# A change to a kernel

A Trainium2 kernel in raw Bass. Each change is traced through the code before it is run; then its result is given, and at the end why.

## The inputs

From the reference program:

~~~python
kernel_name = 'mk_macaron_d2_jaxref_r8_a1f1e8'
~~~

The reference program's inputs, by name, type and shape:

~~~text
L0_attn_x: float32 [4, 1024, 128]
L0_attn_Wq: float32 [128, 128]
L0_attn_Wk: float32 [128, 128]
L0_attn_Wv: float32 [128, 128]
L0_attn_Wo: float32 [128, 128]
L0_ffn_Wr: float32 [128, 4]
L0_ffn_br: float32 [4]
L0_ffn_We1: float32 [4, 128, 512]
L0_ffn_be1: float32 [4, 512]
L0_ffn_We2: float32 [4, 512, 128]
L0_ffn_be2: float32 [4, 128]
L1_attn_Wq: float32 [128, 128]
L1_attn_bq: float32 [128]
L1_attn_Wk: float32 [128, 128]
L1_attn_bk: float32 [128]
L1_attn_Wv: float32 [128, 128]
L1_attn_bv: float32 [128]
L1_attn_Wo: float32 [128, 128]
L1_attn_bo: float32 [128]
L1_attn_beta: float32 [16]
L1_attn_t: float32 [16]
L1_attn_ln_w: float32 [128]
L1_attn_ln_b: float32 [128]
L1_ffn_w_gate: float32 [128, 8]
L1_ffn_w_g: float32 [8, 128, 176]
L1_ffn_w_u: float32 [8, 128, 176]
L1_ffn_w_d: float32 [8, 176, 128]
~~~

## The kernel

This version passes the check below. Parts that the changes do not touch are left out, as marked.

~~~python
from contextlib import ExitStack
import numpy as np
import concourse.bass as bass
from concourse import mybir
F32 = mybir.dt.float32
BF16 = mybir.dt.bfloat16
I32 = mybir.dt.int32
ALU = mybir.AluOpType
ACT = mybir.ActivationFunctionType
AX = mybir.AxisListType
P = 128
B, T, D = 4, 1024, 128
H, DH = 16, 8
TOK = B * T
NT = TOK // P
TT = T // P
HEADS = B * H
CH = 512
# ... lines 19 to 27 left out
RING = 4
SIGN_OFF = 0x7FFFFFFF
class Chain:
    def __init__(self, eng, sem, base=0):
        self.eng, self.sem, self.n = eng, sem, base
# ... lines 33 to 36 left out
class Mem:
    def __init__(self, nc, ctx, tag):
        self.nc, self.ctx, self.tag, self.sems = nc, ctx, tag, []
    def sb(self, name, shape, dt=F32):
        return self.ctx.enter_context(self.nc.sbuf_tensor(f"{self.tag}_{name}", shape, dt))
    def ps(self, name, shape, dt=F32):
        return self.ctx.enter_context(self.nc.psum_tensor(f"{self.tag}_{name}", shape, dt))
    def sem(self, name):
        self.sems.append(self.ctx.enter_context(self.nc.semaphore(f"{self.tag}_{name}")))
        return self.sems[-1]
    def clear_sems(self):
# ... lines 48 to 50 left out
        with self.nc.Block() as block:
            @block.gpsimd
            def _(pool):
                for a, b in zip(starts, ends):
                    self.nc.gpsimd.sem_clear(range(a, b))
def ln_transposed(nc, tag, X, XNT, ident, add_to_x=False):
    with ExitStack() as ctx:
# ... lines 58 to 65 left out
        pt = m.ps("pt", [P, 2, CH])
        stats_done, mv_done, ve_ready, lnv, rs_ready = (m.sem(x) for x in ("stats", "mvs", "ve", "lnv", "rsr"))
        dve_chain, xn_ready, turned, evacuated = (m.sem(x) for x in ("chain", "xnr", "turned", "evac"))
        x_added = m.sem("xadd")
        with nc.Block() as block:
            @block.vector
            def _(dve):
# ... lines 73 to 95 left out
            if add_to_x:
                @block.gpsimd
                def _(pool):
# ... lines 99 to 106 left out
            def _(act):
# ... lines 108 to 118 left out
            def _(pe):
                with pe.Fori(0, NT // 8) as i:
                    for g in range(2):
                        pe.wait_ge(xn_ready, 8 * i + 4 * g + 4)
                        pe.wait_ge(evacuated, 2 * i)
                        for q in range(4):
                            last = nc.tensor.transpose(pt[:, g, q * P:(q + 1) * P], xn[:, g, q, :], ident[:])
# ... lines 126 to 133 left out
def ffn0(nc, tag, X, XNT, ident, rank, w):
    with ExitStack() as ctx:
# ... lines 136 to 143 left out
        top = m.sb("top", [P, NT])
# ... lines 145 to 151 left out
        loaded, routed, chain, mask_ready = (m.sem(x) for x in ("loaded", "routed", "chain", "mask"))
        h_done, relu_done, y_done, added = (m.sem(x) for x in ("h", "relu", "y", "added"))
        with nc.Block() as block:
            @block.sync
            def _(sp):
# ... lines 157 to 163 left out
            def _(pe):
                pe.wait_ge(loaded, 96)
                for k in range(NT):
                    last = nc.tensor.matmul(psr[:, k, :], XNT[:, k * P:(k + 1) * P], wr[:], start=True, stop=True)
# ... lines 168 to 174 left out
                def output(c, e):
                    s = E0 * c + e
                    pe.wait_ge(relu_done, FT0 * s + FT0)
                    if e >= 2:
                        pe.wait_ge(added, 4 * (s - 1))
                    elif not isinstance(c, int):
                        pe.wait_ge(added, 4 * (s - 1))
                    for q in range(4):
                        for j in range(FT0):
                            last = nc.tensor.matmul(psy[:, e % 2, q, :], hid[:, e % 2, j, q * P:(q + 1) * P],
                                                    w2[:, e * FT0 + j, :], start=(j == 0), stop=(j == FT0 - 1))
                    last.then_inc(y_done, 1)
# ... lines 187 to 196 left out
            def _(act):
# ... lines 198 to 213 left out
            def _(dve):
# ... lines 215 to 237 left out
def ffn1(nc, tag, X, XNT, ident, rank, w):
    with ExitStack() as ctx:
# ... lines 240 to 247 left out
        top = m.sb("top", [P, NT])
# ... lines 249 to 257 left out
        identb = m.sb("identb", [P, P], BF16)
# ... lines 259 to 265 left out
        loaded, ident_ready, routed, chain, e2 = (m.sem(x) for x in ("loaded", "identb", "routed", "chain", "e2"))
# ... lines 267 to 269 left out
        with nc.Block() as block:
            @block.sync
            def _(sp):
# ... lines 273 to 278 left out
            def _(pool):
                nc.gpsimd.memset(gate3[:], 0.0).then_inc(cleared, 1)
            @block.tensor
            def _(pe):
                pe.wait_ge(loaded, 80)
                pr_out = psg[:, 0, 0:NT * E1].rearrange("p (k e) -> p k e", e=E1)
                for k in range(NT):
                    last = nc.tensor.matmul(pr_out[:, k, :], XNT[:, k * P:(k + 1) * P], wgate[:],
# ... lines 287 to 290 left out
                for c in range(NCH):
# ... lines 292 to 294 left out
                    for q in range(4):
                        last = nc.tensor.transpose(out[0:96, q * P:(q + 1) * P], gate3[:, 4 * c + q, :], identb[:])
# ... lines 297 to 313 left out
                def output(c, first):
                    pe.wait_ge(hid_done, KT1 * c + KT1)
                    if not first:
                        pe.wait_ge(added, 4 * c)
                    for q in range(4):
                        for k in range(KT1):
                            last = nc.tensor.matmul(psy[:, 0, q, :], hid[:, k, q * P:(q + 1) * P], wd[:, k, :],
                                                    start=(k == 0), stop=(k == KT1 - 1))
                    last.then_inc(y_done, 1)
# ... lines 323 to 328 left out
            def _(act):
# ... lines 330 to 347 left out
            def _(dve):
                nc.vector.tensor_copy(identb[:], ident[:]).then_inc(ident_ready, 1)
                dve.wait_ge(routed, 1)
                link = Chain(dve, chain)
                link(nc.vector.tensor_copy(score[:], psg[:, 0, 0:NT * E1].rearrange("p (k e) -> p k e", e=E1)))
                first_argmax(link, nc, one1, score, top, pref, eq, rank, E1)
                link(nc.vector.scalar_tensor_tensor(rest[:], one1[:], -3.0e38, score[:], ALU.mult, ALU.add))
                first_argmax(link, nc, one2, rest, top2, pref, eq, rank, E1)
                nc.vector.tensor_tensor(pr[:, 0, :], top2[:], top[:], ALU.subtract).then_inc(e2, 1)
# ... lines 357 to 398 left out
def project(nc, tag, XNT, V, qd, kd, w, biased, ones):
    with ExitStack() as ctx:
# ... lines 401 to 406 left out
        parts = m.sb("parts", [P, 2, SPLIT, CH], BF16)
        r1 = m.sb("r1", [P, 2, CH])
        psq = m.ps("psq", [P, 2, CH])
        psv = m.ps("psv", [P, 4, D])
        loaded, q_done, hi_done, r1_done, mid_done, lo_done = (
            m.sem(x) for x in ("loaded", "qd", "hi", "r1", "mid", "lo"))
        stored = [m.sem("stored_q"), m.sem("stored_k")]
        v_done, v_out, ones_set = m.sem("vd"), m.sem("vo"), m.sem("ones")
        loads = 6 if biased else 3
        with nc.Block() as block:
            @block.sync
            def _(sp):
# ... lines 419 to 425 left out
                with sp.Fori(0, B) as b:
                    for half in range(2):
                        for n, dst in enumerate((qd, kd)):
                            sp.wait_ge(lo_done, 4 * b + 2 * half + n + 1)
                            for s in range(SPLIT):
                                sp.dma_start(dst[s, bass.ds(b * H, H), :, half * CH:(half + 1) * CH],
# ... lines 432 to 436 left out
            def _(pe):
                pe.wait_ge(loaded, 16 * loads)
                def chunk(c, first):
                    for n, wT in enumerate((wqT, wkT)):
                        if not first:
                            pe.wait_ge(r1_done, 2 * c - 1 + n)
                        nc.tensor.matmul(psq[:, n, :], wT[:], XNT[:, bass.ds(c * CH, CH)], start=True, stop=True)\
# ... lines 444 to 447 left out
                for c in range(NCH):
                    if c:
                        pe.wait_ge(v_out, 4 * c)
                    for q in range(4):
                        last = nc.tensor.matmul(psv[:, q, :], XNT[:, (4 * c + q) * P:(4 * c + q + 1) * P], wvT[:],
                                                start=True, stop=True)
                    last.then_inc(v_done, 1)
            @block.scalar
            def _(act):
# ... lines 457 to 470 left out
            def _(dve):
# ... lines 472 to 486 left out
                for c in range(NCH):
                    dve.wait_ge(v_done, c + 1)
                    for q in range(4):
                        b, t = c // 2, (4 * c + q) % TT
# ... lines 491 to 498 left out
def project_out(nc, tag, X, F, ident, w, normed):
    with ExitStack() as ctx:
# ... lines 501 to 513 left out
        ptr = m.ps("ptr", [P, 2, CH])
        psy = m.ps("psy", [P, 2, CH])
        loaded, turned, copied, y_done, added, chain, ve_ready, lnv, st, ag, p1, p2 = (
            m.sem(x) for x in ("loaded", "turned", "copied", "yd", "added", "chain", "ve", "lnv", "st", "ag", "p1", "p2"))
        loads = 4 if normed else 1
        with nc.Block() as block:
            @block.sync
            def _(sp):
# ... lines 522 to 527 left out
            def _(pe):
                pe.wait_ge(loaded, 16 * loads)
                def turn(k):
                    if k >= 2:
                        pe.wait_ge(copied, k - 1)
                    nc.tensor.transpose(ptr[:, k % 2, 0:P], F[k], ident[:]).then_inc(turned, 1)
# ... lines 534 to 543 left out
            def _(act):
# ... lines 545 to 549 left out
                if normed:
# ... lines 551 to 553 left out
                    nc.scalar.activation(rs[:], rs[:], ACT.Exp, scale=-0.5).then_inc(lnv, 1)
            @block.vector
            def _(dve):
# ... lines 557 to 566 left out
                with dve.Fori(0, NT) as i:
                    nc.vector.bn_stats(stats[:, i, :], y[:, i, :]).then_inc(st, 1)
                dve.wait_ge(st, NT)
                for i in range(NT):
                    nc.vector.bn_aggr(mv[:, i, :], stats[:, i, :]).then_inc(ag, 1)
                dve.wait_ge(ag, NT)
                nc.vector.tensor_scalar(ve[:], mv[:, :, 1], LN_EPS, None, ALU.add).then_inc(ve_ready, 1)
                dve.wait_ge(ve_ready, 1)
                dve.wait_ge(lnv, 2)
                link = Chain(dve, chain)
                link(nc.vector.tensor_tensor(t1[:], rs[:], rs[:], ALU.mult))
                link(nc.vector.tensor_tensor(t2[:], t1[:], ve[:], ALU.mult))
                link(nc.vector.tensor_scalar(t1[:], t2[:], -0.5, 1.5, ALU.mult, ALU.add))
                link(nc.vector.tensor_tensor(t2[:], rs[:], t1[:], ALU.mult))
                with dve.Fori(0, NT) as k:
                    nc.vector.tensor_scalar(y[:, k, :], y[:, k, :], mv[:, k, 0:1], t2[:, bass.ds(k, 1)],
                                            ALU.subtract, ALU.mult).then_inc(p1, 1)
                dve.wait_ge(p1, NT)
                lwb = lw[:].unsqueeze(1).broadcast_to([P, NT, D])
                lbb = lb[:].unsqueeze(1).broadcast_to([P, NT, D])
                link(nc.vector.tensor_tensor(y[:], y[:], lwb, ALU.mult))
                link(nc.vector.tensor_tensor(X[:], X[:], lbb, ALU.add))
                link(nc.vector.tensor_tensor(X[:], X[:], y[:], ALU.add))
        m.clear_sems()
def load_stacks(eng, Q, K, qd, kd, g, sem):
    for i in range(SPLIT):
        rows = slice(i * SPLIT * DH, (i + 1) * SPLIT * DH)
        eng.dma_start(Q[rows, :], qd[:, g]).then_inc(sem, 16)
        eng.dma_start(K[rows, :], kd[i, g].unsqueeze(0).broadcast_to([SPLIT, DH, T])).then_inc(sem, 16)
STACK_DMAS = 2 * SPLIT
def clear_stacks(eng, Qs, Ks, sem):
    n = 0
    for Q in Qs:
        eng.memset(Q[64:96, :], 0.0).then_inc(sem, 1)
        eng.memset(Q[96:128, :], 0.0).then_inc(sem, 1)
        n += 2
    for K in Ks:
        eng.memset(K[64:96, :], 0.0).then_inc(sem, 1)
        eng.memset(K[96:128, :], 1.0).then_inc(sem, 1)
        n += 2
    return n
def attend_causal(nc, tag, V, F, qd, kd, ident, masks):
    SLOTS = HEADS // 2
# ... lines 610 to 616 stand in the diff
        K = [m.sb(f"K{r}", [P, T], BF16) for r in range(2 * RING)]
        mask_nm = m.sb("mask_nm", [P, P], BF16)
# ... lines 619 to 625 stand in the diff
        rows = m.sb("rows", [2 * SPLIT * TT, P], BF16)
# ... lines 627 to 633 stand in the diff
            m.sem(x) for x in ("loaded", "identb", "cleared", "vhc", "negc"))
        stack_in = [m.sem(f"stack{r}") for r in range(RING)]
# ... lines 636 to 649 stand in the diff
            with eng.Fori(1, SLOTS // UNROLL) as it:
                for j in range(UNROLL):
                    body(it, j)
            for j in range(LT + 1):
                body(SLOTS // UNROLL, j)
        with nc.Block() as block:
            @block.gpsimd
            def _(pool):
                pool.wait_ge(cleared, clear_stacks(nc.gpsimd, Q, K, cleared))
                nc.gpsimd.memset(Vh[:], 0.0).then_inc(vh_cleared, 1)
                pool.wait_ge(vh_cleared, 1)
                def body(it, j):
                    s = at(it, j, LT)
                    if s is None:
                        return
                    if not (isinstance(s, int) and s < 2):
                        pool.wait_ge(pv_done, TT * (s - 1))
                    for u in range(2):
                        nc.gpsimd.tensor_copy(Vh[:, (j - LT) % 2, u, :, 0:DH + 1], V[:, 2 * s + u, :, :])\
                            .then_inc(vh_ready, 1)
                slots(pool, body)
            @block.sync
            def _(sp):
                sp.dma_start(mask_nm[:], masks[0]).then_inc(loaded, 16)
                sp.dma_start(mask_mn[:], masks[1]).then_inc(loaded, 16)
# ... lines 675 to 681 stand in the diff
                    sp.wait_ge(rows_sb, s + 1)
                    for u in range(2):
                        n = SPLIT * TT
                        sp.dma_start(Q[2 * r + u][ONES_ROW:ONES_ROW + SPLIT, :].rearrange("s (t n) -> s t n", n=P),
                                     rows[u * n:(u + 1) * n, :])\
                            .then_inc(rows_in[r], 16)
                load(0, 0, False)
                load(1, 1, False)
                for j in range(UNROLL):
                    load(j + 2, (j + 2) % RING, j + 2 >= RING)
                    send_rows(j, j)
                with sp.Fori(1, SLOTS // UNROLL - 1) as it:
                    for j in range(UNROLL):
                        load(UNROLL * it + j + 2, (j + 2) % RING, True)
                        send_rows(UNROLL * it + j, j)
                for j in range(UNROLL):
                    s = SLOTS - UNROLL + j
                    if s + 2 < SLOTS:
                        load(s + 2, (j + 2) % RING, True)
                    send_rows(s, j)
            @block.tensor
# ... lines 703 to 764 stand in the diff
                    if not (isinstance(s, int) and s < LT + 1):
                        pe.wait_ge(f_done, 2 * (s - LT))
                    nc.tensor.transpose(ptr[:].bitcast(BF16)[:, 0:P], neg[:], identb[:]).then_inc(rows_turned, 1)
                def turn_out(s, rows_before):
                    pe.wait_ge(o_sb, s + 1)
                    if rows_before is not None:
                        pe.wait_ge(rows_sb, rows_before + 1)
                    else:
                        pe.wait_ge(rows_sb, SLOTS)
                        pe.wait_ge(f_done, 2 * s)
                    for c in range(4):
                        last = nc.tensor.transpose(ptr[:, c * P:(c + 1) * P], osb[:, c * P:(c + 1) * P], ident[:])
                    last.then_inc(o_turned, 1)
                def body(it, j):
                    sm, sr, st, so = at(it, j, 0), at(it, j, 1), at(it, j, LT), at(it, j, LT + 1)
                    if sm is not None:
                        pe.wait_ge(stack_in[j % RING], PAIR_LOADS * (it + 1))
# ... lines 782 to 811 stand in the diff
                        act.wait_ge(o_turned, s)
# ... lines 813 to 822 stand in the diff
            def _(dve):
                nc.vector.tensor_copy(identb[:], ident[:]).then_inc(identb_ready, 1)
# ... lines 825 to 846 stand in the diff
                    if n == 0:
                        dve.wait_ge(o_turned, s + 1)
                        if not (isinstance(s, int) and s < 1):
                            dve.wait_ge(f_done, 2 * s)
                        nc.vector.reciprocal(rz[:], o[:, :, :, DH]).then_inc(rz_done, 1)
                    else:
# ... lines 853 to 881 stand in the diff
    SLOTS = HEADS * TT // 2
    PER = TT // 2
    UNROLL = PER * RING
    LS, LT, LE, LP = 4, 6, 6, 7
    SC = DH ** -0.5
    EDGE = 8
    CUT = 25 * T // 32
    with ExitStack() as ctx:
        m = Mem(nc, ctx, tag)
        Q = [m.sb(f"Q{r}", [P, T], BF16) for r in range(RING)]
        K = [m.sb(f"K{r}", [P, T], BF16) for r in range(RING)]
        identb = m.sb("identb", [P, P], BF16)
        Vh = m.sb("Vh", [P, 2, TT, 32])
        parh = m.sb("parh", [P, RING, 2])
        mx = m.sb("mx", [P, 2, TT])
        rem = m.sb("rem", [P, TT])
        neg3 = m.sb("neg3", [P, SPLIT, TT], BF16)
        rows = m.sb("rows", [SPLIT * TT, P], BF16)
        pt = [m.sb(f"pt{r}", [P, 2, T]) for r in range(4)]
        sg = [m.sb(f"sg{r}", [P, 2, T]) for r in range(4)]
        shifted = m.sb("shifted", [P, 2, CUT])
        osb = m.sb("osb", [P, CH])
        rz = m.sb("rz", [P, 4, 4])
        fw = m.sb("fw", [P, 4, 4, DH])
        pm = m.ps("pm", [P, T])
        pa = m.ps("pa", [P, T])
        pb = m.ps("pb", [P, T])
        po = m.ps("po", [P, CH])
        ptr = m.ps("ptr", [P, CH])
        identb_ready, cleared, vh_cleared = (m.sem(x) for x in ("identb", "cleared", "vhc"))
        stack_in = [m.sem(f"stack{r}") for r in range(RING)]
        rows_in = [m.sem(f"rowsin{r}") for r in range(RING)]
        max_mm, max_red, parts_ready, rows_turned, rows_sb, chain = (
            m.sem(x) for x in ("maxmm", "maxred", "parts", "rturned", "rsb", "chain"))
        abs_mm, abs_done, shift_done, sq_pool, sq_dve, ln_done, sig_done = (
            m.sem(x) for x in ("absmm", "abs", "shift", "sqp", "sqd", "ln", "sig"))
        tau_mm, tau_exp, vh_ready, par_ready, pv_done, o_sb, o_turned, f_done, rz_done, weighed = (
            m.sem(x) for x in ("taumm", "tauexp", "vh", "par", "pv", "osb", "oturned", "fd", "rz", "weighed"))
        HEAD_LOADS = 16 * STACK_DMAS
        def at(it, j, lag):
            s = UNROLL * it + (j - lag)
            return None if isinstance(s, int) and not 0 <= s < SLOTS else s
        def head(it, j, lag):
            return RING * it + (j - lag) // PER
        def slots(eng, body):
            for j in range(UNROLL):
                body(0, j)
            with eng.Fori(1, SLOTS // UNROLL) as it:
                for j in range(UNROLL):
                    body(it, j)
            for j in range(LP + 2):
                body(SLOTS // UNROLL, j)
        def some(x, least=1):
            return not (isinstance(x, int) and x < least)
        with nc.Block() as block:
            @block.gpsimd
            def _(pool):
                pool.wait_ge(cleared, clear_stacks(nc.gpsimd, Q, K, cleared))
                nc.gpsimd.memset(Vh[:], 0.0).then_inc(vh_cleared, 1)
                pool.wait_ge(vh_cleared, 1)
                def body(it, j):
                    s = at(it, j, LS)
                    if s is None:
                        return
                    h = head(it, j, LS)
                    if (j - LS) % PER == 0:
                        if some(h, 2):
                            pool.wait_ge(pv_done, PER * (h - 1))
                        nc.gpsimd.tensor_copy(parh[:, ((j - LS) // PER) % RING, :], par[:, h, :])\
                            .then_inc(par_ready, 1)
                        nc.gpsimd.tensor_copy(Vh[:, ((j - LS) // PER) % 2, :, 0:DH + 1], V[:, h, :, :])\
                            .then_inc(vh_ready, 1)
# ... lines 954 to 968 left out
            def _(sp):
                sp.wait_ge(cleared, 4 * RING)
                def load(h, r, wait):
                    if wait:
                        sp.wait_ge(tau_mm, TT * (h - RING) + TT)
                    load_stacks(sp, Q[r], K[r], qd, kd, h, stack_in[r])
                def send_rows(h, r):
                    sp.wait_ge(rows_sb, h + 1)
                    sp.dma_start(Q[r][ONES_ROW:ONES_ROW + SPLIT, :].rearrange("s (t n) -> s t n", n=P),
# ... lines 978 to 993 left out
            def _(pe):
                pe.wait_ge(identb_ready, 1)
                def scores(out, lhsT, rhs, t, rows_, sem):
                    for lo in range(0, T, CH):
                        last = nc.tensor.matmul(out[:, lo:lo + CH], lhsT[0:rows_, t * P:(t + 1) * P],
                                                rhs[0:rows_, lo:lo + CH], start=True, stop=True)
                    last.then_inc(sem, 1)
                def weigh(it, j, s, i):
                    h, k, r = head(it, j, LP), (j - LP) % PER, (j - LP) % 4
                    t = 2 * k + i
                    if i == 0:
                        pe.wait_ge(tau_exp, 2 * s + 2)
                        pe.wait_ge(sig_done, s + 1)
                    if t == 0:
                        pe.wait_ge(vh_ready, h + 1)
                        if some(h):
                            pe.wait_ge(o_sb, h)
                    for q, (wts, half) in enumerate(((pt[r], 0), (pt[r], 1), (sg[r], 0), (sg[r], 1))):
                        last = nc.tensor.matmul(po[32 * q:32 * q + 32, :], Vh[:, ((j - LP) // PER) % 2, t, :],
                                                wts[:, i, half * CH:(half + 1) * CH],
                                                start=(t == 0), stop=(t == TT - 1))
                    if i:
                        last.then_inc(pv_done, 1)
                def body(it, j):
                    sm, ss, st, sp_ = at(it, j, 0), at(it, j, LS), at(it, j, LT), at(it, j, LP)
                    rm, rs, rt = (((j - lag) // PER) % RING for lag in (0, LS, LT))
                    if sm is not None and j % PER == 0:
                        pe.wait_ge(stack_in[rm], HEAD_LOADS * (it + 1))
                    if st is not None and (j - LT) % PER == 0:
                        pe.wait_ge(rows_in[rt], 16 * (it + (j - LT) // PER // RING + 1))
                    for i in range(2):
                        if sm is not None:
                            if some(2 * sm + i):
                                pe.wait_ge(max_red, 2 * sm + i)
                            scores(pm, Q[rm], K[rm], 2 * (j % PER) + i, 96, max_mm)
                        if ss is not None:
                            if some(2 * ss + i):
                                pe.wait_ge(abs_done, 2 * ss + i)
                            scores(pa, K[rs], Q[rs], 2 * ((j - LS) % PER) + i, 96, abs_mm)
                        if i and sp_ is not None:
                            weigh(it, j, sp_, 0)
                        if st is not None:
                            if some(2 * st + i):
                                pe.wait_ge(tau_exp, 2 * st + i)
                            scores(pb, K[rt], Q[rt], 2 * ((j - LT) % PER) + i, P, tau_mm)
                        if i and sp_ is not None:
                            weigh(it, j, sp_, 1)
                    if j % PER == 0 and at(it, j, 1) is not None:
                        h = head(it, j, 1)
                        pe.wait_ge(parts_ready, h + 1)
                        if some(h, 2):
                            pe.wait_ge(f_done, h - 1)
                        nc.tensor.transpose(ptr[:].bitcast(BF16)[0:SPLIT * TT, 0:P],
                                            neg3[:].rearrange("p s t -> p (s t)"), identb[:])\
                            .then_inc(rows_turned, 1)
                    if (j - LP - 1) % PER == PER - 1 and at(it, j, LP + 1) is not None:
                        h = head(it, j, LP + 1)
                        pe.wait_ge(o_sb, h + 1)
                        if isinstance(h, int) and h + 3 > HEADS:
                            pe.wait_ge(rows_sb, HEADS)
                            pe.wait_ge(f_done, h)
                        else:
                            pe.wait_ge(rows_sb, h + 2)
                        for c in range(4):
                            last = nc.tensor.transpose(ptr[:, c * P:(c + 1) * P], osb[:, c * P:(c + 1) * P],
                                                       ident[:])
                        last.then_inc(o_turned, 1)
                slots(pe, body)
            @block.scalar
            def _(act):
                nc.scalar.preload_act_table_set("natural_log_exp_and_others")
                def body(it, j):
                    st, se, so = at(it, j, LT), at(it, j, LE), at(it, j, LP + 1)
                    for i in range(2):
                        if st is not None:
                            act.wait_ge(tau_mm, 2 * st + i + 1)
                            if i == 0 and some(st, 4):
                                act.wait_ge(pv_done, st - 3)
                            nc.scalar.activation(pt[(j - LT) % 4][:, i, :], pb[:], ACT.Exp, scale=SC)\
                                .then_inc(tau_exp, 1)
                        if i == 0 and so is not None and (j - LP - 1) % PER == PER - 1:
                            h = head(it, j, LP + 1)
                            act.wait_ge(pv_done, PER * h + PER)
                            if some(h):
                                act.wait_ge(o_turned, h)
                            nc.scalar.activation(osb[:], po[:], ACT.Copy).then_inc(o_sb, 1)
                        if se is not None:
# ... lines 1081 to 1088 left out
                            else:
                                act.wait_ge(ln_done, se + 1)
                                nc.scalar.activation(buf[:], buf[:], ACT.Exp, scale=-1.0).then_inc(sig_done, 1)
                slots(act, body)
            @block.vector
            def _(dve):
                nc.vector.tensor_copy(identb[:], ident[:]).then_inc(identb_ready, 1)
                def part(it, j, n):
                    if j % PER or at(it, j, 1) is None:
                        return
                    h, top = head(it, j, 1), mx[:, ((j - 1) // PER) % 2, :]
                    if n == 0:
                        dve.wait_ge(max_red, TT * h + TT)
                        if some(h):
                            dve.wait_ge(rows_turned, h)
                        nc.vector.tensor_scalar(neg3[:, 0, :], top, -1.0, None, ALU.mult).then_inc(chain, 1)
                    else:
                        dve.wait_ge(chain, 4 * h + n)
                    if n == 1:
                        nc.vector.scalar_tensor_tensor(rem[:], top, -1.0, neg3[:, 0, :], ALU.mult, ALU.subtract)\
                            .then_inc(chain, 1)
                    if n == 2:
                        nc.vector.tensor_copy(neg3[:, 1, :], rem[:]).then_inc(chain, 1)
                    if n == 3:
                        nc.vector.tensor_tensor(rem[:], rem[:], neg3[:, 1, :], ALU.subtract).then_inc(chain, 1)
                    if n == 4:
                        nc.vector.tensor_copy(neg3[:, 2, :], rem[:]).then_inc(parts_ready, 1)
                def output(it, j, n):
                    if (j - LP - 2) % PER != PER - 1 or at(it, j, LP + 2) is None:
                        return
                    h = head(it, j, LP + 2)
                    o = ptr[:].rearrange("p (c q k) -> p c q k", c=4, q=4)
                    if n == 0:
                        dve.wait_ge(o_turned, h + 1)
                        if some(h):
                            dve.wait_ge(weighed, h)
                        nc.vector.reciprocal(rz[:], o[:, :, :, DH]).then_inc(rz_done, 1)
                    if n == 1:
                        dve.wait_ge(rz_done, h + 1)
                        if some(h):
                            dve.wait_ge(f_done, h)
                        nc.vector.tensor_tensor(fw[:], o[:, :, :, 0:DH], rz[:].unsqueeze(3).broadcast_to([P, 4, 4, DH]),
                                                ALU.mult).then_inc(weighed, 1)
                    if n == 2:
                        dve.wait_ge(weighed, h + 1)
                        nc.vector.tensor_tensor(F[:, :, h, :].rearrange("p (s c) d -> p s c d", s=2),
                                                fw[:, :, 0:2, :].rearrange("p c s d -> p s c d"),
                                                fw[:, :, 2:4, :].rearrange("p c s d -> p s c d"), ALU.add)\
                            .then_inc(f_done, 1)
                def body(it, j):
                    sm, ss = at(it, j, 0), at(it, j, LS)
                    part(it, j, 0)
                    for i in range(2):
                        if sm is not None:
                            t = 2 * (j % PER) + i
                            dve.wait_ge(max_mm, 2 * sm + i + 1)
                            nc.vector.tensor_reduce(mx[:, (j // PER) % 2, t:t + 1], pm[:], AX.X, ALU.max)\
                                .then_inc(max_red, 1)
                        part(it, j, 2 * i + 1)
                        output(it, j, 2 * i)
                        if ss is not None:
                            dve.wait_ge(abs_mm, 2 * ss + i + 1)
                            if i == 0 and some(ss, 4):
                                dve.wait_ge(pv_done, ss - 3)
# ... lines 1153 to 1172 left out
def load_sharpness(nc, tag, par, beta, t):
    with ExitStack() as ctx:
# ... lines 1175 to 1177 left out
        loaded, chain = m.sem("loaded"), m.sem("chain")
        with nc.Block() as block:
            @block.sync
            def _(sp):
# ... lines 1182 to 1184 left out
            def _(dve):
# ... lines 1186 to 1194 left out
def program(nc, x, out, w, stop=99):
# ... lines 1196 to 1199 left out
    with ExitStack() as ctx:
        m = Mem(nc, ctx, "all")
        X = m.sb("X", [P, NT, D])
        XNT = m.sb("XNT", [P, TOK])
# ... lines 1204 to 1209 left out
        with nc.Block() as block:
            @block.sync
            def _(sp):
# ... lines 1213 to 1217 left out
        F = XNT[:].rearrange("p (t h d) -> p t h d", h=HEADS, t=TT)
        l0 = {k[3:]: v for k, v in w.items() if k.startswith("f0_")}
        a0 = {k[3:]: v for k, v in w.items() if k.startswith("a0_")}
# ... lines 1221 to 1244 left out
        with nc.Block() as block:
            @block.sync
            def _(sp):
# ... lines 1248 to 1271 left out
    for part in range(SPLIT):
# ... lines 1273 to 1288 left out
~~~

## The check

Each version is built for the chip and then run in the instruction-level simulator with its race detector on. The run must end, and the outputs must be finite and agree with the reference within bounds. A version can fail by a data race, a semaphore race, a deadlock, NaN or inf, wrong values, a read of memory that it has not written, or a refusal by the build. The simulator fills memory that was never written with NaN and refuses most reads of bytes that still belong to an earlier tile.

## Change 1, to the kernel above

~~~diff
--- before.py
+++ after.py
@@ -610,7 +610,10 @@
     UNROLL = RING
     LT = 2
     SC = DH ** -0.5
-    ORDER = [t for k in range(TT // 2) for t in (k, TT - 1 - k)]
+    MAXIMA = [(u, t, half) for u in range(2) for t in range(TT) for half in range(2) if half * CH < (t + 1) * P]
+    WEIGHTS = [(u, t, half) for t in range(TT) for u in range(2) for half in range(2) if t * P < (half + 1) * CH]
+    NP = len(MAXIMA)
+    done = [1 + max(y for y, (_, t, _) in enumerate(WEIGHTS) if t == k) for k in range(TT)]
     with ExitStack() as ctx:
         m = Mem(nc, ctx, tag)
         Q = [m.sb(f"Q{r}", [P, T], BF16) for r in range(2 * RING)]
@@ -619,7 +622,7 @@
         mask_mn = m.sb("mask_mn", [P, P], BF16)
         identb = m.sb("identb", [P, P], BF16)
         Vh = m.sb("Vh", [P, 2, 2, TT, 32])
-        mx = m.sb("mx", [P, 2, 2, TT])
+        mx = m.sb("mx", [P, 2, 2, 2, TT])
         rem = m.sb("rem", [P, 2, TT])
         neg = m.sb("neg", [P, P], BF16)
         neg3 = neg[:, 0:2 * SPLIT * TT].rearrange("p (u s t) -> p u s t", u=2, s=SPLIT)
@@ -627,7 +630,8 @@
         pt = m.sb("pt", [P, 2, 2, T])
         osb = m.sb("osb", [P, CH])
         rz = m.sb("rz", [P, 4, 4])
-        sc = m.ps("sc", [P, 3, T])
+        pm = m.ps("pm", [P, 3, CH])
+        pb = m.ps("pb", [P, 3, CH])
         po = m.ps("po", [P, CH])
         ptr = m.ps("ptr", [P, CH])
         loaded, identb_ready, cleared, vh_cleared, neg_cleared = (
@@ -636,14 +640,16 @@
         rows_in = [m.sem(f"rowsin{r}") for r in range(RING)]
         max_mm, max_red, parts_ready, rows_turned, rows_sb, chain = (
             m.sem(x) for x in ("maxmm", "maxred", "parts", "rturned", "rsb", "chain"))
-        tau_mm, tau_exp, vh_ready, pv_done, o_sb, o_turned, f_done, rz_done = (
-            m.sem(x) for x in ("taumm", "tauexp", "vh", "pv", "osb", "oturned", "fd", "rz"))
+        tau_exp = [m.sem(f"tauexp{r}") for r in range(3)]
+        tau_mm, vh_ready, pv_done, o_sb, o_turned, f_done, rz_done = (
+            m.sem(x) for x in ("taumm", "vh", "pv", "osb", "oturned", "fd", "rz"))
         PAIR_LOADS = 16 * 2 * STACK_DMAS
         def at(it, j, lag):
             s = UNROLL * it + (j - lag)
             return None if isinstance(s, int) and not 0 <= s < SLOTS else s
-        def buffer(j, x, weights):
-            return (32 * j + 2 * x + weights) % 3
+        def wait_from(eng, sem, value):
+            if not (isinstance(value, int) and value <= 0):
+                eng.wait_ge(sem, value)
         def slots(eng, body):
             for j in range(UNROLL):
                 body(0, j)
@@ -675,7 +681,7 @@
                 sp.wait_ge(cleared, 8 * RING)
                 def load(s, r, wait):
                     if wait:
-                        sp.wait_ge(tau_mm, 16 * (s - RING) + 16)
+                        sp.wait_ge(tau_mm, NP * (s - RING) + NP)
                     for u in range(2):
                         load_stacks(sp, Q[2 * r + u], K[2 * r + u], qd, kd, 2 * s + u, stack_in[r])
                 def send_rows(s, r):
@@ -703,62 +709,46 @@
             def _(pe):
                 pe.wait_ge(loaded, 32)
                 pe.wait_ge(identb_ready, 1)
-                def scores_max(it, j, x):
-                    s, st = at(it, j, 0), at(it, j, LT)
-                    t, u = ORDER[x // 2], x % 2
-                    r, w, out = 2 * (j % RING) + u, (t + 1) * P, sc[:, buffer(j, x, 0), :]
-                    if st is None or isinstance(st, int) and st == 0:
-                        need = 16 * s + (x - 2 if x or j else 0)
-                        if need > 0:
-                            pe.wait_ge(max_red, need)
-                        if st is not None and x >= 2:
-                            pe.wait_ge(tau_exp, x - 1)
-                    elif x == 0 and j == 0:
-                        pe.wait_ge(max_red, 16 * s)
-                    else:
-                        pe.wait_ge(tau_exp, 16 * st + x - (2 if x == 1 and j == 0 else 1))
-                    for lo in range(0, w, CH):
-                        hi = min(lo + CH, w)
-                        nc.tensor.matmul(out[:, lo:hi], Q[r][0:96, t * P:(t + 1) * P], K[r][0:96, lo:hi],
-                                         start=True, stop=(hi < w))
-                    nc.tensor.matmul(out[:, w - P:w], identb[:], mask_nm[:], start=False, stop=True)\
-                        .then_inc(max_mm, 1)
-                def scores_tau(it, j, x):
-                    s, sm = at(it, j, LT), at(it, j, 0)
-                    t, u = ORDER[x // 2], x % 2
-                    r, lo, out = 2 * ((j - LT) % RING) + u, t * P, sc[:, buffer(j, x, 1), :]
-                    if sm is None:
-                        pe.wait_ge(max_red, 16 * SLOTS)
-                        pe.wait_ge(tau_exp, 16 * s + x - (2 if x or j else 0))
-                    elif x or j:
-                        pe.wait_ge(max_red, 16 * sm + x)
-                    else:
-                        pe.wait_ge(tau_exp, 16 * s)
-                    for a in range(lo // CH * CH, T, CH):
-                        a0 = max(a, lo)
-                        last = nc.tensor.matmul(out[:, a0:a + CH], K[r][:, t * P:(t + 1) * P], Q[r][:, a0:a + CH],
-                                                start=True, stop=(a > lo))
-                        if a <= lo:
-                            last = nc.tensor.matmul(out[:, lo:lo + P], identb[:], mask_mn[:], start=False, stop=True)
+                def scores_max(s, j, y):
+                    u, t, half = MAXIMA[y]
+                    r, lo, hi = 2 * (j % RING) + u, half * CH, min((half + 1) * CH, (t + 1) * P)
+                    diagonal = hi == (t + 1) * P
+                    wait_from(pe, max_red, NP * s + y - 2)
+                    out = pm[:, y % 3, :]
+                    last = nc.tensor.matmul(out[:, 0:hi - lo], Q[r][0:96, t * P:(t + 1) * P], K[r][0:96, lo:hi],
+                                            start=True, stop=not diagonal)
+                    if diagonal:
+                        last = nc.tensor.matmul(out[:, hi - lo - P:hi - lo], identb[:], mask_nm[:],
+                                                start=False, stop=True)
+                    last.then_inc(max_mm, 1)
+                def scores_tau(s, j, y):
+                    u, t, half = WEIGHTS[y]
+                    r, lo, hi = 2 * (j % RING) + u, max(half * CH, t * P), (half + 1) * CH
+                    diagonal = lo == t * P
+                    wait_from(pe, tau_exp[y % 3], NP // 3 * s + y // 3)
+                    out = pb[:, y % 3, :]
+                    last = nc.tensor.matmul(out[:, lo % CH:CH], K[r][:, t * P:(t + 1) * P], Q[r][:, lo:hi],
+                                            start=True, stop=not diagonal)
+                    if diagonal:
+                        last = nc.tensor.matmul(out[:, lo % CH:lo % CH + P], identb[:], mask_mn[:],
+                                                start=False, stop=True)
                     last.then_inc(tau_mm, 1)
-                def weigh(s, j, k):
-                    t = ORDER[k]
-                    pe.wait_ge(tau_exp, 16 * s + 2 * k + 2)
-                    if k == 0:
+                def weigh(s, j, t):
+                    final = done[t] - 1
+                    pe.wait_ge(tau_exp[final % 3], NP // 3 * s + final // 3 + 1)
+                    if t == 0:
                         pe.wait_ge(vh_ready, 2 * s + 2)
                         if not (isinstance(s, int) and s < 1):
                             pe.wait_ge(o_sb, s)
                     for u in range(2):
-                        for odd in range(2):
-                            c0 = (t + 1 - odd) // 2
-                            if c0 == TT // 2:
+                        for half in range(2):
+                            lo, hi = max(half * CH, t * P), (half + 1) * CH
+                            if lo >= hi:
                                 continue
-                            q = 2 * u + odd
-                            wts = pt[:, u, k % 2, :].rearrange("p (c h n) -> p c h n", h=2, n=P)[:, c0:, odd, :]
-                            final = [o for o in ORDER if (o + 1 - odd) // 2 < TT // 2][-1]
-                            last = nc.tensor.matmul(po[32 * q:32 * q + 32, c0 * P:CH].rearrange("p (c n) -> p c n", n=P),
-                                                    Vh[:, j % 2, u, t, :], wts,
-                                                    start=(k == 0), stop=(t == final))
+                            q = 2 * u + half
+                            last = nc.tensor.matmul(po[32 * q:32 * q + 32, lo - half * CH:CH],
+                                                    Vh[:, j % 2, u, t, :], pt[:, u, t % 2, lo:hi],
+                                                    start=(t == 0), stop=(lo + P == hi))
                     last.then_inc(pv_done, 1)
                 def turn_rows(s):
                     pe.wait_ge(parts_ready, s + 1)
@@ -782,30 +772,31 @@
                     if st is not None:
                         jt = j - LT
                         pe.wait_ge(rows_in[jt % RING], 32 * (it + jt // RING + 1))
-                    for x in range(16):
+                    for y in range(NP):
                         if sm is not None:
-                            scores_max(it, j, x)
-                        if x == 6 and sr is not None:
+                            scores_max(sm, j, y)
+                        if y == 9 and sr is not None:
                             turn_rows(sr)
                         if st is not None:
-                            scores_tau(it, j, x)
-                            if x % 2 and x >= 3:
-                                weigh(st, j - LT, x // 2 - 1)
-                        if x == 10 and so is not None:
+                            scores_tau(st, j - LT, y)
+                            if y - 2 in done:
+                                weigh(st, j - LT, done.index(y - 2))
+                        if y == 15 and so is not None:
                             turn_out(so, sr)
                     if st is not None:
-                        weigh(st, j - LT, TT - 1)
+                        for t in range(TT):
+                            if done[t] >= NP - 2:
+                                weigh(st, j - LT, t)
                 slots(pe, body)
             @block.scalar
             def _(act):
-                def exp_tau(s, j, x):
-                    k, u = divmod(x, 2)
-                    t = ORDER[k]
-                    act.wait_ge(tau_mm, 16 * s + x + 1)
-                    if k >= 2 or not (isinstance(s, int) and s < 1):
-                        act.wait_ge(pv_done, TT * s + k - 1)
-                    nc.scalar.activation(pt[:, u, k % 2, t * P:T], sc[:, buffer(j, x, 1), t * P:T], ACT.Exp, scale=SC)\
-                        .then_inc(tau_exp, 1)
+                def exp_tau(s, y):
+                    u, t, half = WEIGHTS[y]
+                    lo, hi = max(half * CH, t * P), (half + 1) * CH
+                    act.wait_ge(tau_mm, NP * s + y + 1)
+                    wait_from(act, pv_done, TT * s + t - 1)
+                    nc.scalar.activation(pt[:, u, t % 2, lo:hi], pb[:, y % 3, lo % CH:CH], ACT.Exp, scale=SC)\
+                        .then_inc(tau_exp[y % 3], 1)
                 def copy_out(s):
                     act.wait_ge(pv_done, TT * s + TT)
                     if not (isinstance(s, int) and s < 1):
@@ -813,10 +804,10 @@
                     nc.scalar.activation(osb[:], po[:], ACT.Copy).then_inc(o_sb, 1)
                 def body(it, j):
                     st, so = at(it, j, LT), at(it, j, LT + 1)
-                    for x in range(16):
+                    for y in range(NP):
                         if st is not None:
-                            exp_tau(st, j, x)
-                        if x == 0 and so is not None:
+                            exp_tau(st, y)
+                        if y == 0 and so is not None:
                             copy_out(so)
                 slots(act, body)
             @block.vector
@@ -825,22 +816,24 @@
                 nc.vector.memset(neg[:], 0.0).then_inc(neg_cleared, 1)
                 dve.wait_ge(neg_cleared, 1)
                 def part(s, j, n):
-                    top = mx[:, (j - 1) % 2]
+                    far, top = mx[:, (j - 1) % 2, 1], mx[:, (j - 1) % 2, 0]
                     if n == 0:
-                        dve.wait_ge(max_red, 16 * s + 16)
-                        if not (isinstance(s, int) and s < 1):
-                            dve.wait_ge(rows_turned, s)
+                        dve.wait_ge(max_red, NP * s + NP)
+                        nc.vector.tensor_tensor(top[:, :, TT // 2:], top[:, :, TT // 2:], far[:, :, TT // 2:], ALU.max)\
+                            .then_inc(chain, 1)
+                    else:
+                        dve.wait_ge(chain, 5 * s + n)
+                    if n == 1:
+                        wait_from(dve, rows_turned, s)
                         nc.vector.tensor_scalar(neg3[:, :, 0, :], top, -1.0, None, ALU.mult).then_inc(chain, 1)
-                    else:
-                        dve.wait_ge(chain, 4 * s + n)
-                    if n == 1:
+                    if n == 2:
                         nc.vector.scalar_tensor_tensor(rem[:], top, -1.0, neg3[:, :, 0, :], ALU.mult, ALU.subtract)\
                             .then_inc(chain, 1)
-                    if n == 2:
+                    if n == 3:
                         nc.vector.tensor_copy(neg3[:, :, 1, :], rem[:]).then_inc(chain, 1)
-                    if n == 3:
+                    if n == 4:
                         nc.vector.tensor_tensor(rem[:], rem[:], neg3[:, :, 1, :], ALU.subtract).then_inc(chain, 1)
-                    if n == 4:
+                    if n == 5:
                         nc.vector.tensor_copy(neg3[:, :, 2, :], rem[:]).then_inc(parts_ready, 1)
                 def output(s, n):
                     o = ptr[:].rearrange("p (c q k) -> p c q k", c=4, q=4)
@@ -853,29 +846,30 @@
                         u = n - 1
                         dve.wait_ge(rz_done, s + 1)
                         nc.vector.tensor_tensor(
-                            F[:, :, 2 * s + u, :].rearrange("p (c h) d -> p c h d", h=2),
+                            F[:, :, 2 * s + u, :].rearrange("p (h c) d -> p c h d", h=2),
                             o[:, :, 2 * u:2 * u + 2, 0:DH],
                             rz[:, :, 2 * u:2 * u + 2].unsqueeze(3).broadcast_to([P, 4, 2, DH]), ALU.mult)\
                             .then_inc(f_done, 1)
                 def body(it, j):
                     sm, sr, so = at(it, j, 0), at(it, j, 1), at(it, j, LT + 1)
-                    for x in range(16):
-                        if x < 5 and sr is not None:
-                            part(sr, j, x)
+                    for y in range(NP):
+                        if y < 6 and sr is not None:
+                            part(sr, j, y)
                         if sm is not None:
-                            t, u = ORDER[x // 2], x % 2
-                            dve.wait_ge(max_mm, 16 * sm + x + 1)
-                            nc.vector.tensor_reduce(mx[:, j % 2, u, t:t + 1], sc[:, buffer(j, x, 0), 0:(t + 1) * P],
+                            u, t, half = MAXIMA[y]
+                            dve.wait_ge(max_mm, NP * sm + y + 1)
+                            nc.vector.tensor_reduce(mx[:, j % 2, half, u, t:t + 1],
+                                                    pm[:, y % 3, 0:min(CH, (t + 1) * P - half * CH)],
                                                     AX.X, ALU.max).then_inc(max_red, 1)
-                        if x == 7 and sr is not None:
+                        if y == 11 and sr is not None:
                             dve.wait_ge(rows_turned, sr + 1)
                             if not (isinstance(sr, int) and sr < 1):
                                 jr = j - 2
                                 dve.wait_ge(rows_in[jr % RING], 32 * (it + jr // RING + 1))
                             nc.vector.tensor_copy(rows[:], ptr[:].bitcast(BF16)[0:2 * SPLIT * TT, 0:P])\
                                 .then_inc(rows_sb, 1)
-                        if 11 <= x < 14 and so is not None:
-                            output(so, x - 11)
+                        if 17 <= y < 20 and so is not None:
+                            output(so, y - 17)
                 slots(dve, body)
         m.clear_sems()
 def attend_both(nc, tag, V, F, par, qd, kd, ident):
~~~

### Trace

1. Hunks in order.
 - Constants: `ORDER` goes; `MAXIMA`, `WEIGHTS`, `NP` and `done` come in.
 - `mx` gains a half axis, becoming [P,2,2,2,8]: 256 bytes per partition.
 - PSUM: `sc` [P,3,1024] becomes `pm` and `pb`, each [P,3,512].
 - `tau_exp` becomes three semaphores. `buffer` goes; `wait_from` comes in.
 - SP's `load` waits `NP * (s - RING) + NP` on `tau_mm`.
 - PE: `scores_max`, `scores_tau` and `weigh` are rewritten, and the body runs 24 steps.
 - ACT: `exp_tau` works on half rows.
 - DVE: `part` has six links (`chain` 5 per pair), reduces go per half, `F` is viewed as `(h c)`, and the rows copy and output move to y = 11 and 17 to 19.

2. Counts. In `MAXIMA`, half 1 needs 512 < (t+1)*128, so t >= 4: 12 per u, 24 in all. In `WEIGHTS`, half 0 needs t < 4: four entries for each t of 0..3 and two for each of 4..7, so 16 + 8 = 24. `NP` fits both lists, and 24 % 3 = 0 keeps slot `y % 3` aligned between pairs. `done` = [4, 8, 12, 16, 18, 20, 22, 24].

3. PSUM space. `pm` takes 3 banks, `pb` 3, `po` 1 and `ptr` 1: eight, all of PSUM, as 6 + 1 + 1 was before. Each slot of 512 fp32 is exactly one bank, so a matmul into one slot cannot collide with a read of another.

4. `pm` reuse. Step G = 24s + y needs the reduce of G-3 finished, which is `max_red` >= G-2; the code has `wait_from(pe, max_red, NP * s + y - 2)`. For s=0, y=0..2 the value is <= 0 and is skipped; y=3 waits for 1; s=1, y=0 waits for 22, the reduce of y=21, slot 0. Correct.

5. `scores_max` shapes. t=0: lo=0, hi=128, diagonal. t=3: hi=512, diagonal. t=5 half 0: hi=512, no mask. t=5 half 1: lo=512, hi=768, width 256, mask on 128:256. The first matmul has start=True over the same columns, so the mask's start=False adds onto freshly set bits, as the Trainium skill's PSUM page describes. The reduce reads `min(CH, (t + 1) * P - half * CH)`, the same width. Nothing unwritten is read.

6. `pb` reuse. `tau_exp[y % 3]` >= 8s + y//3 means the exp of y-3 is done. At s=1, y=0 it wants 8, all of pair 0's slot 0 exps, the last being y=21. Columns: t=2 half 0 gives 256:512 with the mask at 256:384; t=2 half 1 gives 0:512, no mask; t=6 half 1 has lo=768, columns 256:512, masked. ACT reads `lo % CH:CH`, exactly what was written. The removed cross-waits between max and tau belonged to the shared `sc` and lose their object.

7. Does `weigh` see every exp it reads? It waits only on the semaphore of `final`. For t=0 it is called at y=6, after scores_tau 4, 5 and 6 waited for exps 1, 2 and 3; exp 0 was waited for at y=3. The same holds for t=1..5, called at y=10, 14, 18, 20, 22. After the loop come t=6 and 7. For t=6, exp 21 is waited for and exp 20 was met at scores_tau(23). For t=7, `tau_exp[2]` reaching 8s+8 shows exp 23, while exp 22 rests on slot 1 with no wait of its own.

8. That last case: exp 22 and exp 23 are consecutive ACTIVATEs on one engine, and the Trainium skill states that ScalarE's queue is strict FIFO. Counted waits such as `act.wait_ge(pv_done, ...)` or `wait_from(pe, max_red, ...)` likewise lean on one engine's increments coming in order; by ScalarE's FIFO, exp 23's increment follows exp 22. This is the thinnest ordering in the change, but it appears to hold.

9. `pt` reuse. exp of t writes slot `t % 2`, last read by weigh t-2, whose count is 8s + t - 1; that is the value waited for. t=0 of pair s wants 8s-1, weigh 6 of the pair before. Correct.

10. Can PE and ACT lock? Exp 8 (t=2) needs weigh 0, issued at PE y=6; PE first needs exp 8 at scores_tau(11). Exp 16 needs weigh 2 (y=14), wanted at 19. Exp 18 needs weigh 3 (y=18), wanted at 21. Exp 20 needs weigh 4 (y=20), wanted at 23. Exp 22 needs weigh 5 (y=22), wanted by weigh 7. Every producer is issued first. Weigh 0 also needs `o_sb` >= s: copy_out of pair s-1 follows ACT's y=0 and needs only the previous body's weigh 7 and turn_out. No cycle.

11. `weigh` arithmetic. At t=0 each of four q regions gets start=True over columns 0:512. Half 0 gets stop at t=3 (384+128=512), half 1 at t=7 (896+128=1024). For t >= 4 half 0 is skipped by `if lo >= hi`. `last` is always u=1, half 1, so `pv_done` rises eight times a pair. `pt[..., lo:hi]` is exactly the range exp wrote.

12. `part`. n=0 takes the max of halves only over `TT // 2:`, so the never-written far entries 0..3 stay unread. It follows `max_red` >= 24s+24. `chain` rises for n=0..4, five, and the waits 5s+1..5s+5 match. `rows_turned` >= s moved to n=1, the first write of `neg3`, so no write escapes it. `mx` slot (j-1)%2 is rewritten only in the next body, after n=5's chain wait.

13. DVE against PE. turn_rows at y=9 needs part 5, at DVE y=5; scores_max(9) needed only reduce 6, so DVE is already past it. The rows copy at DVE y=11 needs turn_rows, and reduces 9 and 10 need scores_max 9 and 10, reachable. turn_out at y=15 needs `rows_sb`, and scores_max(15) needs reduce 12, after the copy. Output at 17..19 needs turn_out. In the tail (it=8, j=1) turn_out(30) waits `rows_sb` 32 and `f_done` 60, both from body j=0.

14. Output layout. Column c*128+p of q = 2u+half is query half*512 + c*128 + p, tile 4*half + c; `(h c)` with h=2 gives 4h + c. `o` already had three free dimensions in this instruction, so the pattern is no deeper.

15. SP: pair s-4's 24 scores_tau precede the reload, and its scores_max ran earlier on PE. All old `ORDER` and `buffer` uses are gone.

16. Weighing: no fault was found. The riskiest access is weigh 7's read of exp 22's half row, closed by `.then_inc(tau_exp[y % 3], 1)` on exp 23, later in ScalarE's FIFO. The version is expected to pass.

Verdict before the run: it passes the check (chance of passing: 87 in 100).

### Result

The version passed the check.

## Why change 1 passed

A near version deadlocked:

~~~text
DeadlockException: Deadlock detected!
simulate(): machine quiescent with 29 timeline(s) still parked — deadlock:
  core 0 I-16764: parked on SemWait { wait: SyncWait { sync_type: semaphore, id: 163, ant_name: Some("a2_pv"), wait_mode: sem_ge_reg, wait_value: None, wait_reg: Some("Pool_tmp_1829") }, receive_overhead_ns: 8 }
  core 0 I-2000: parked on SemWait { wait: SyncWait { sync_type: semaphore, id: 158, ant_name: Some("a2_rsb"), wait_mode: sem_ge_imm, wait_value: Some(3), wait_reg: None }, receive_overhead_ns: 0 }
[cut]
~~~

From that version to this one:

~~~diff
--- before.py
+++ after.py
@@ -641,6 +641,7 @@
         max_mm, max_red, parts_ready, rows_turned, rows_sb, chain = (
             m.sem(x) for x in ("maxmm", "maxred", "parts", "rturned", "rsb", "chain"))
-        tau_mm, tau_exp, vh_ready, pv_done, o_sb, o_turned, f_done, rz_done = (
-            m.sem(x) for x in ("taumm", "tauexp", "vh", "pv", "osb", "oturned", "fd", "rz"))
+        tau_exp = [m.sem(f"tauexp{r}") for r in range(3)]
+        tau_mm, vh_ready, pv_done, o_sb, o_turned, f_done, rz_done = (
+            m.sem(x) for x in ("taumm", "vh", "pv", "osb", "oturned", "fd", "rz"))
         PAIR_LOADS = 16 * 2 * STACK_DMAS
         def at(it, j, lag):
@@ -725,5 +726,5 @@
                     r, lo, hi = 2 * (j % RING) + u, max(half * CH, t * P), (half + 1) * CH
                     diagonal = lo == t * P
-                    wait_from(pe, tau_exp, NP * s + y - 2)
+                    wait_from(pe, tau_exp[y % 3], NP // 3 * s + y // 3)
                     out = pb[:, y % 3, :]
                     last = nc.tensor.matmul(out[:, lo % CH:CH], K[r][:, t * P:(t + 1) * P], Q[r][:, lo:hi],
@@ -734,5 +735,6 @@
                     last.then_inc(tau_mm, 1)
                 def weigh(s, j, t):
-                    pe.wait_ge(tau_exp, NP * s + done[t])
+                    final = done[t] - 1
+                    pe.wait_ge(tau_exp[final % 3], NP // 3 * s + final // 3 + 1)
                     if t == 0:
                         pe.wait_ge(vh_ready, 2 * s + 2)
@@ -783,5 +785,7 @@
                             turn_out(so, sr)
                     if st is not None:
-                        weigh(st, j - LT, TT - 1)
+                        for t in range(TT):
+                            if done[t] >= NP - 2:
+                                weigh(st, j - LT, t)
                 slots(pe, body)
             @block.scalar
@@ -793,5 +797,5 @@
                     wait_from(act, pv_done, TT * s + t - 1)
                     nc.scalar.activation(pt[:, u, t % 2, lo:hi], pb[:, y % 3, lo % CH:CH], ACT.Exp, scale=SC)\
-                        .then_inc(tau_exp, 1)
+                        .then_inc(tau_exp[y % 3], 1)
                 def copy_out(s):
                     act.wait_ge(pv_done, TT * s + TT)
~~~

The easiest place to break is the set of `weigh` calls for each pair. Inside the loop they hang on `if y - 2 in done:`, with `done` = [4, 8, 12, 16, 18, 20, 22, 24] and y ending at 23. That gives t=0..5, at y = 6, 10, 14, 18, 20, 22; t=6 would need y=24. The rule comes from the code: `pv_done` must rise TT = 8 times a pair, since `copy_out` waits for `TT * s + TT`. The lines that keep it are `for t in range(TT):` and `if done[t] >= NP - 2:`, which issue t=6 and t=7 after the loop.

The near version issued only `weigh(st, j - LT, TT - 1)` there, so `pv_done` stops at 7 for pair 0. ACT then waits for 8 in `copy_out(0)`, after pair 1's exp of y=0, and PE waits in pair 1's `scores_tau` at y=4 for `tau_exp` to reach 26, the exp of y=1, before `turn_rows(2)` at y=9.

The message fits: a register wait on `a2_pv` is likely Pool's `TT * (s - 1)`, 8 at s=2. The wait for 3 on `a2_rsb` is likely SP's `send_rows(2)`, because that turn never came. Splitting `tau_exp` into three does not explain this deadlock; the split without the added call was not run.

The trace in hindsight. Step 7 decided it: it places t=1..5 at y = 10, 14, 18, 20, 22 and t=6 and 7 after the loop, and step 11 counts eight `pv_done` increments a pair. The recount agrees. 

Step 16 names exp 22's read as the riskiest access, whereas the near version broke on the missing t=6 call, which the trace covers without singling out. Step 8 leans on ScalarE's strict FIFO for the order of increments on two semaphores, which it says only "appears to hold"; the simulator's race detector accepted it, and that settles nothing about the chip. The result settles the deadlock questions of steps 10 and 13 in the simulator.

To carry over. When consumer calls in a software pipeline fire on a lagged condition such as `y - 2 in done`, list every call the loop bounds actually reach and check that the drain issues the rest, so that the counted semaphore gets its full total per pair.
